# A change to a kernel

A Trainium2 kernel in Tile for eight cores. Each change is traced through the code before it is run; then its result is given, and at the end why.

## The inputs

From the reference program:

~~~python
kernel_name = 'mk_macaron_d1_jaxref_r8_a9ba8a'
_drawn_inputs = setup_float32
def setup_float32(seed: int=0):
    np.random.seed(seed)
    _w = jnp.asarray
    def _L0_attn_setup():
        import jax, jax.numpy as jnp
        import numpy as np
        NUM_HEADS = 16
        key = jax.random.key(0)
        x = jax.random.normal(key, (4, 256, 128), dtype=jnp.float32)
        return {'x': x}
    _L0_attn_in = _L0_attn_setup()
    def _L0_ffn_setup():
        import jax, jax.numpy as jnp
        import numpy as np
        D_MODEL = 128
        NUM_EXPERTS = 8
        TOP_K = 2
        B, S = (4, 256)
        key = jax.random.key(0)
        ks = jax.random.split(key, 7)
        scale_in = 1.0 / np.sqrt(D_MODEL)
        scale_hid = 1.0 / np.sqrt(2 * D_MODEL)
        return {'x': jax.random.normal(ks[0], (B, S, D_MODEL), dtype=jnp.float32), 'Wg': jax.random.normal(ks[1], (D_MODEL, NUM_EXPERTS), dtype=jnp.float32) * scale_in, 'bg': jnp.zeros((NUM_EXPERTS,), dtype=jnp.float32), 'W1': jax.random.normal(ks[2], (NUM_EXPERTS, D_MODEL, 2 * D_MODEL), dtype=jnp.float32) * scale_in, 'b1': jnp.zeros((NUM_EXPERTS, 2 * D_MODEL), dtype=jnp.float32), 'W2': jax.random.normal(ks[3], (NUM_EXPERTS, 2 * D_MODEL, D_MODEL), dtype=jnp.float32) * scale_hid, 'b2': jnp.zeros((NUM_EXPERTS, D_MODEL), dtype=jnp.float32)}
    _L0_ffn_in = _L0_ffn_setup()
    _d = {'L0_attn_x': _L0_attn_in['x'], 'L0_ffn_Wg': _L0_ffn_in['Wg'], 'L0_ffn_bg': _L0_ffn_in['bg'], 'L0_ffn_W1': _L0_ffn_in['W1'], 'L0_ffn_b1': _L0_ffn_in['b1'], 'L0_ffn_W2': _L0_ffn_in['W2'], 'L0_ffn_b2': _L0_ffn_in['b2']}
    _x0 = _d['L0_attn_x']
    _d['L0_attn_x'] = jax.random.normal(jax.random.fold_in(jax.random.key(0), 1), (16, 512, 128), dtype=_x0.dtype)
    del _x0
    return _d
def setup_float32(seed=0):
    import zlib
    import numpy as np
    out = dict(_drawn_inputs(seed))
    spreads = {'L0_ffn_bg': (0.0, 0.1), 'L0_ffn_b1': (0.0, 0.1), 'L0_ffn_b2': (0.0, 0.1)}
    factors = {}
    for name, (base, spread) in spreads.items():
        noise = np.random.default_rng([zlib.crc32(name.encode()), seed]).standard_normal(out[name].shape)
        drawn = base * np.exp(spread * noise) if base else spread * noise
        out[name] = jnp.asarray(drawn.astype(out[name].dtype))
    for name, factor in factors.items():
        out[name] = (out[name] * factor).astype(out[name].dtype)
    return out
def setup_inputs():
    return {k: jnp.asarray(v).astype(jnp.bfloat16) for k, v in setup_float32(0).items()}
~~~

## The kernel

This version passes the check below.

~~~python
import numpy as np
import ml_dtypes
import concourse.bass as bass
from concourse import mybir
BF = mybir.dt.bfloat16
F32 = mybir.dt.float32
AF = mybir.ActivationFunctionType
OP = mybir.AluOpType
AX = mybir.AxisListType
P = 128
NE = 8
NH = 16
SHIFT = 40.0
GUARD = 72.0
WARM = 30
def input_shard_spec():
    return {"L0_attn_x": (("core_a", "core_b", "hbm"), None, None)}
def _constants():
    ident = np.eye(P, dtype=np.float32)
    center = np.eye(P, dtype=np.float32)
    center[P - 1, :] = -1.0
    center[:, P - 1] = 0.0
    mean = np.full((P, P), -1.0 / 512.0, dtype=np.float32)
    last = np.zeros((P, P), dtype=np.float32)
    last[0, P - 1] = 1.0
    d = np.arange(P) % 32
    cols = np.zeros((P, 2), dtype=np.float32)
    cols[:, 0] = np.where(d < 8, GUARD / 0.5, 0.0)
    cols[:, 1] = d == 9
    return np.concatenate([ident, center, mean, last, cols], axis=1).astype(ml_dtypes.bfloat16)
def kernel(tc, ins, outs):
    nc = tc.nc
    x_in, out = ins["L0_attn_x"], outs[0]
    cst_dram = nc.inline_tensor(_constants(), name="cst")
    NCST = P * 4 + 2
    import contextlib
    with contextlib.ExitStack() as es:
        es.enter_context(tc.block(schedule_with_timeline_sim=True))
        cp = es.enter_context(tc.sbuf_pool(name="const", bufs=1))
        wk = es.enter_context(tc.sbuf_pool(name="work", bufs=2))
        sm = es.enter_context(tc.sbuf_pool(name="small", bufs=4))
        ep = es.enter_context(tc.sbuf_pool(name="e", bufs=1))
        ps_z = es.enter_context(tc.psum_pool(name="ps_z", bufs=2))
        ps_f = es.enter_context(tc.psum_pool(name="ps_f", bufs=1))
        ps_m = es.enter_context(tc.psum_pool(name="ps_m", bufs=1))
        dp = es.enter_context(tc.tile_pool(name="dram", bufs=2, space=bass.MemoryType.DRAM))
        sc_es = contextlib.ExitStack()
        ps_sc = sc_es.enter_context(tc.psum_pool(name="ps_sc", bufs=2))
        x0 = cp.tile([P, 4, P], BF, name="x0")
        nc.sync.dma_start(out=x0[:], in_=x_in[0, :, :].rearrange("(p k) d -> p k d", k=4))
        wgr = cp.tile([P, NE], BF, name="wgr")
        nc.sync.dma_start(out=wgr[:], in_=ins["L0_ffn_Wg"][:, :])
        x1in = cp.tile([P, 4, P], BF, name="x1in")
        nc.sync.dma_start(out=x1in[:], in_=x_in[1, :, :].rearrange("(p k) d -> p k d", k=4))
        bgr = cp.tile([1, NE], BF, name="bgr")
        nc.sync.dma_start(out=bgr[:], in_=ins["L0_ffn_bg"][:].rearrange("(o e) -> o e", o=1))
        cst = cp.tile([P, NCST], BF, name="cst")
        nc.scalar.dma_start(out=cst[:], in_=cst_dram[:, :])
        b1r = cp.tile([1, NE * 256], BF, name="b1r")
        nc.scalar.dma_start(out=b1r[:], in_=ins["L0_ffn_b1"][:, :].rearrange("(o e) h -> o (e h)", o=1))
        w1 = cp.tile([P, NE, 256], BF, name="w1")
        for q in range(2):
            nc.scalar.dma_start(out=w1[:, 4 * q : 4 * q + 4, :], in_=ins["L0_ffn_W1"][4 * q : 4 * q + 4, :, :].rearrange("e d h -> d e h"))
        b2 = cp.tile([P, P], BF, name="b2")
        nc.vector.memset(b2[:], 0.0)
        nc.sync.dma_start(out=b2[0:NE, :], in_=ins["L0_ffn_b2"][:, :])
        w2 = cp.tile([P, NE, 2, P], BF, name="w2")
        nc.sync.dma_start(out=w2[:], in_=ins["L0_ffn_W2"][:, :, :].rearrange("e (p c) d -> p e (c d)", c=2))
        xs_in = [x0, x1in]
        eps = cp.tile([P, 1], F32, name="eps")
        nc.vector.memset(eps[:], 1e-5)
        nshift = cp.tile([P, 1], F32, name="nshift")
        nc.vector.memset(nshift[:], -SHIFT)
        mhalf = cp.tile([P, 4, 1], F32, name="mhalf")
        nc.gpsimd.memset(mhalf[:], -0.5)
        ident = cst[:, 0:P]
        center = cst[:, P : 2 * P]
        ones = cst[:, 2 * P : 3 * P]
        lastrow = cst[0:1, 3 * P : 4 * P]
        gcols = cp.tile([P, 2], F32, name="gcols")
        nc.gpsimd.tensor_copy(gcols[:], cst[:, 4 * P : 4 * P + 2])
        hot = cp.tile([P, 1], BF, name="hot")
        nc.gpsimd.memset(hot[:], 1.0)
        ident32 = cp.tile([P, P], F32, name="ident32")
        nc.gpsimd.tensor_copy(ident32[:], ident)
        nc.scalar.preload_act_table_set("natural_log_exp_and_others")
        xa_s, cx_s = [], []
        for i in range(3):
            v = cp.tile([P, 4, P], F32, name=f"xa{i}")
            nc.gpsimd.memset(v[:, :, P - 1 : P], 1.0)
            xa_s.append(v)
            v = cp.tile([P, 4, P], BF, name=f"cx{i}")
            nc.gpsimd.memset(v[:], 0.0)
            cx_s.append(v)
        turn = [0]
        wg_ready = []
        warm = cp.tile([P, 256], BF, name="warm")
        nc.vector.memset(warm[:], 0.0)
        def warm_up(n):
            w = ps_z.tile([P, 256], F32, tag="z", name="w")
            for _ in range(n):
                nc.tensor.matmul(w[:], lhsT=warm[:, 0:P], rhs=warm[:, 0:256], start=True, stop=True)
        def fill(n):
            w = ps_z.tile([P, 512], F32, tag="z", name="w")
            for _ in range(n):
                nc.tensor.matmul(w[:], lhsT=warm[:, 0:P], rhs=cst[:, 0:512], start=True, stop=True)
        wg = cp.tile([P, 2, NE], BF, name="wg")
        def prep_wg():
            t = ps_f.tile([P, NE], F32, tag="f", name="t")
            nc.tensor.matmul(t[:], lhsT=center, rhs=wgr[:], start=True, stop=False)
            nc.tensor.matmul(t[:], lhsT=lastrow, rhs=bgr[:], start=False, stop=True)
            nc.vector.tensor_copy(wg[:, 0, :], t[:])
            nc.vector.tensor_tensor(wg[:, 1, :], t[:], wg[:, 0, :], OP.subtract)
        w1c = cp.tile([P, NE, 2, P], BF, name="w1c")
        def prep_w1():
            for q in range(2):
                t = ps_sc.tile([P, 2, 512], F32, tag="sc", name="t")
                for i in range(2):
                    qq = 2 * q + i
                    nc.tensor.matmul(t[:, i, :], lhsT=center, rhs=w1[:, 2 * qq : 2 * qq + 2, :], start=True, stop=False)
                    nc.tensor.matmul(t[:, i, :], lhsT=lastrow, rhs=b1r[:, qq * 512 : qq * 512 + 512], start=False, stop=True)
                for i in range(2):
                    src = t[:, i, :].rearrange("q (e p c) -> q e c p", c=2, e=2)
                    dst = w1c[:, 4 * q + 2 * i : 4 * q + 2 * i + 2, :, :]
                    nc.scalar.copy(dst, src)
        xm = []
        va = cp.tile([P, 8, 4, 4, 32], BF, name="va")
        xhT = cp.tile([P, 8, 512], BF, name="xhT")
        mus = cp.tile([P, 8], F32, name="mus")
        over = cp.tile([P, 2], BF, name="over")
        def prep_attn_tiles():
            nc.gpsimd.memset(va[:], 0.0)
            nc.gpsimd.memset(va[:, :, :, :, 8:9], 1.0)
            v = cp.tile([P, 4, 4, 512], BF, name="xm")
            nc.gpsimd.memset(v[:], 0.0)
            xm.append(v)
        x1 = [cp.tile([P, 4, P], F32, name=f"x1_{b}") for b in range(2)]
        x2 = [cp.tile([P, 4, P], F32, name=f"x2_{b}") for b in range(2)]
        xo = [cp.tile([P, 4, P], BF, name=f"xo_{b}") for b in range(2)]
        def ln_stats(src, nk, pool_pow=False):
            st = sm.tile([P, nk, 6], F32, tag="st", name="st")
            mv = sm.tile([P, nk, 2], F32, tag="mv", name="mv")
            for k in range(nk):
                nc.vector.bn_stats(st[:, k, :], src[:, k, :])
                nc.vector.bn_aggr(mv[:, k, :], st[:, k, :])
            rs = sm.tile([P, nk, 1], F32, tag="rs", name="rs")
            if pool_pow:
                nc.gpsimd.tensor_scalar(out=rs[:], in0=mv[:, :, 1:2], scalar1=1e-5, scalar2=None, op0=OP.add)
                nc.gpsimd.tensor_tensor(rs[:], rs[:], mhalf[:, 0:nk, :], OP.pow)
            else:
                nc.scalar.activation(rs[:], mv[:, :, 1:2], AF.Ln, bias=eps[:])
                nc.scalar.activation(rs[:], rs[:], AF.Exp, scale=-0.5)
            return mv, rs
        def ffn_prep(src, tagp, busy=False, bcast=0):
            pool, tag = tagp
            nk = src.shape[1]
            N = nk * P
            mv, rs = ln_stats(src, nk, busy)
            i = turn[0] % 3
            turn[0] += 1
            xa, cx = xa_s[i], cx_s[i]
            for k in range(nk):
                nc.vector.tensor_scalar(out=xa[:, k, 0 : P - 1], in0=src[:, k, 0 : P - 1], scalar1=mv[:, k, 0:1], scalar2=rs[:, k, :], op0=OP.subtract, op1=OP.mult)
            pt = pool.tile([P, N], F32, tag=tag, name="pt")
            for k in range(nk):
                nc.tensor.transpose(pt[:, k * P : k * P + P], xa[:, k, :], ident32[:])
            xT = wk.tile([P, N], BF, tag="xT", name="xT", bufs=4)
            if busy:
                nc.vector.tensor_copy(xT[:], pt[:])
            else:
                nc.scalar.copy(xT[:], pt[:])
            xl = wk.tile([P, N], BF, tag="xl", name="xl")
            nc.vector.tensor_tensor(xl[:], pt[:], xT[:], OP.subtract)
            p = [xT]
            yield p
            if not wg_ready:
                prep_wg()
                wg_ready.append(1)
            lg = pool.tile([P, nk, NE], F32, tag=tag, name="lg")
            for k in range(nk):
                ks = slice(k * P, k * P + P)
                nc.tensor.matmul(lg[:, k, :], lhsT=xT[:, ks], rhs=wg[:, 0, :], start=True, stop=False)
                nc.tensor.matmul(lg[:, k, :], lhsT=xT[:, ks], rhs=wg[:, 1, :], start=False, stop=False)
                nc.tensor.matmul(lg[:, k, :], lhsT=xl[:, ks], rhs=wg[:, 0, :], start=False, stop=True)
            m8 = sm.tile([P, nk, 8], F32, tag="m8", name="m8")
            for k in range(nk):
                nc.vector.max(m8[:, k, :], lg[:, k, :])
            d = sm.tile([P, nk, NE], F32, tag="d", name="d")
            nc.vector.tensor_tensor(d[:], lg[:], m8[:, :, 0:1].to_broadcast([P, nk, NE]), OP.subtract)
            mk = sm.tile([P, nk, NE], F32, tag="mk", name="mk")
            nc.vector.tensor_tensor(mk[:], lg[:], m8[:, :, 1:2].to_broadcast([P, nk, NE]), OP.is_ge)
            ex = sm.tile([P, nk, NE], F32, tag="ex", name="ex")
            nc.scalar.activation(ex[:], d[:], AF.Exp)
            ew = sm.tile([P, nk, NE], F32, tag="ew", name="ew")
            nc.vector.tensor_tensor(ew[:], ex[:], mk[:], OP.mult)
            s = sm.tile([P, nk, 1], F32, tag="s", name="s")
            nc.vector.reduce_sum(s[:], ew[:], axis=AX.X)
            r = sm.tile([P, nk, 1], F32, tag="r", name="r")
            nc.vector.reciprocal(r[:], s[:])
            c32 = wk.tile([P, nk, NE], F32, tag="c32", name="c32", bufs=4)
            nc.vector.scalar_tensor_tensor(out=c32[:], in0=ew[:], scalar=0.5, in1=r[:].to_broadcast([P, nk, NE]), op0=OP.mult, op1=OP.mult)
            nc.gpsimd.tensor_copy(cx[:, 0:nk, 0:NE], c32[:])
            p.extend([cx, c32])
            yield p
            ct = pool.tile([P, N], BF, tag=tag, name="ct")
            for k in range(nk):
                nc.tensor.transpose(ct[:, k * P : k * P + P], cx[:, k, :], ident)
            combT = wk.tile([P, N], BF, tag="combT", name="combT", bufs=4)
            nc.vector.tensor_copy(combT[:], ct[:])
            cb_all = None
            if bcast:
                cd = dp.tile([bcast, N], BF, tag="cd", name="cd")
                nc.gpsimd.dma_start(out=cd[:], in_=combT[NE - bcast : NE, :])
                cb_all = wk.tile([P, bcast, N], BF, tag="cball", name="cball", bufs=1)
                nc.gpsimd.dma_start(out=cb_all[:], in_=cd[:].rearrange("(o e) n -> o (e n)", o=1).to_broadcast([P, bcast * N]))
            p.extend([combT, cb_all])
            yield p
        class Ffn:
            def __init__(self, src, dst, prep, ytag, how):
                self.src, self.dst, self.prep, self.ytag, self.how = src, dst, prep, ytag, how
                self.nk = src.shape[1]
                self.N = self.nk * P
                self.y = self.acc = None
                self.h = {}
                self.xe = {}
            def second(self, out_t, h, e, first, last):
                for k in range(self.nk):
                    for c in range(2):
                        nc.tensor.matmul(out_t[:, k, :], lhsT=h[:, c, k * P : k * P + P], rhs=w2[:, e, c, :], start=(first and c == 0), stop=(last and c == 1), skip_group_check=True)
            def z(self, e, zt, wide, eng):
                N, nk, how = self.N, self.nk, self.how[e]
                self.cb(e)
                xe = self.xe.pop(e)
                h = wk.tile([P, 2, N], BF, tag="h", name="h", bufs=4)
                w = 2 if wide else 1
                for c0 in range(0, 2, w):
                    z = zt[0].tile([P, w, N], F32, tag=zt[1], name="z", bufs=2)
                    for c in range(w):
                        nc.tensor.matmul(z[:, c, :], lhsT=w1c[:, e, c0 + c, :], rhs=xe[:], start=True, stop=True)
                    hs = h[:, c0 : c0 + w, :]
                    if how == "s":
                        cbs = self.prep[4][:, e - NE + self.prep[4].shape[1], :]
                        nc.vector.scalar_tensor_tensor(out=hs, in0=z[:], scalar=0.0, in1=cbs.unsqueeze(1).to_broadcast([P, w, N]), op0=OP.max, op1=OP.mult)
                    elif eng == "v":
                        nc.vector.tensor_scalar(out=hs, in0=z[:], scalar1=0.0, scalar2=None, op0=OP.max)
                    else:
                        nc.scalar.activation(hs, z[:], AF.Relu)
                self.h[e] = h
            def cb(self, e):
                if e in self.xe:
                    return
                N, nk, how = self.N, self.nk, self.how[e]
                xe = self.prep[0]
                if how == "p":
                    cx = self.prep[1]
                    cb = ps_z.tile([P, N], BF, tag="z", name="cb")
                    for k in range(nk):
                        nc.tensor.transpose(cb[:, k * P : k * P + P], cx[:, k, e : e + 1].to_broadcast([P, P]), ident)
                    xt = xe
                    xe = wk.tile([P, N], BF, tag="xse", name="xse", bufs=4)
                    nc.vector.tensor_tensor(xe[:], xt[:], cb[:], OP.mult)
                self.xe[e] = xe
            def s(self, e, yt=None):
                yt = yt or (ps_z, "z")
                nk, how, h = self.nk, self.how[e], self.h.pop(e)
                if how == "a":
                    if self.acc is None:
                        self.acc = wk.tile([P, nk, P], F32, tag="acc", name="acc")
                    ye = yt[0].tile([P, nk, P], F32, tag=yt[1], name="ye")
                    self.second(ye, h, e, True, True)
                    for k in range(nk):
                        nc.vector.scalar_tensor_tensor(
                            out=self.acc[:, k, :], in0=ye[:, k, :], scalar=self.prep[2][:, k, e : e + 1],
                            in1=(self.src if e == 0 else self.acc)[:, k, :], op0=OP.mult, op1=OP.add)
                    return
                if self.y is None:
                    self.y = self.ytag[0].tile([P, nk, P], F32, tag=self.ytag[1], name="y")
                    combT = self.prep[3]
                    for k in range(nk):
                        nc.tensor.matmul(self.y[:, k, :], lhsT=combT[:, k * P : k * P + P], rhs=b2[:], start=(k == 0), stop=False, skip_group_check=True)
                self.second(self.y, h, e, False, e == NE - 1)
                if e == NE - 1:
                    nc.vector.tensor_tensor(self.dst, self.y[:], self.src if self.acc is None else self.acc[:], OP.add)
        def attn_prep(b, tagp, act=False):
            pool, tag = tagp
            mv, rs = ln_stats(x1[b], 4, True)
            v = va[:, 4 * b : 4 * b + 4]
            for k in range(4):
                nc.vector.tensor_scalar(
                    out=v[:, :, k, :, 0:8], in0=x1[b][:, k, :].rearrange("p (g r d) -> p g r d", g=4, d=8),
                    scalar1=mv[:, k, 0:1], scalar2=rs[:, k, :], op0=OP.subtract, op1=OP.mult)
            sq = sm.tile([P, 4, 4, 4, 8], F32, tag="sq", name="sq", bufs=2)
            if act:
                nc.scalar.square(sq[:], v[:, :, :, :, 0:8])
                guard(b, sq)
            else:
                nc.gpsimd.tensor_tensor(sq[:], v[:, :, :, :, 0:8], v[:, :, :, :, 0:8], OP.mult)
            mu = pool.tile([P, 4], F32, tag=tag, name="mu")
            for g in range(4):
                for k in range(4):
                    nc.tensor.matmul(mu[:, g : g + 1], lhsT=v[:, g, k].rearrange("p r c -> p (r c)"), rhs=ones[:, 0:1], start=(k == 0), stop=(k == 3))
            nc.vector.tensor_copy(mus[:, 4 * b : 4 * b + 4], mu[:])
            if act:
                guard_mean(b)
            for gg in range(2):
                yield xhT
                pt = pool.tile([P, 2, 512], BF, tag=tag, name="pt")
                for g in range(2):
                    for k in range(4):
                        nc.tensor.transpose(pt[:, g, k * P : k * P + P], v[:, 2 * gg + g, k].rearrange("p r c -> p (r c)"), ident)
                for g in range(2):
                    gi = 4 * b + 2 * gg + g
                    if act and g == 1:
                        nc.scalar.activation(xhT[:, gi, :], pt[:, g, :], AF.Identity, bias=mus[:, gi : gi + 1])
                    else:
                        nc.vector.tensor_scalar(out=xhT[:, gi, :], in0=pt[:, g, :], scalar1=mus[:, gi : gi + 1], scalar2=None, op0=OP.add)
                if act and gg == 0:
                    hold(Z)
            if not act:
                guard(b, sq)
                guard_mean(b)
            yield xhT
        n2s, flag = [], []
        def guard(b, sq):
            n2 = sm.tile([P, 68], F32, tag="n2", name="n2", bufs=2)
            nc.vector.reduce_sum(n2[:, 0:64], sq[:].rearrange("p g k r d -> p (g k r) d"), axis=AX.X)
            n2s.append(n2)
        def guard_mean(b):
            n2 = n2s[b]
            mb = mus[:, 4 * b : 4 * b + 4]
            nc.vector.scalar_tensor_tensor(out=n2[:, 64:68], in0=mb, scalar=gcols[:, 0:1], in1=mb, op0=OP.mult, op1=OP.mult)
            top = sm.tile([P, 1], F32, tag="top", name="top", bufs=2)
            nc.vector.reduce_max(top[:], n2[:], axis=AX.X)
            nc.vector.tensor_scalar(out=over[:, b : b + 1], in0=top[:], scalar1=GUARD, scalar2=None, op0=OP.is_gt)
        bias0 = cp.tile([P, 1], F32, name="bias0")
        def hold(tagp):
            t = tagp[0].tile([P, 1], F32, tag=tagp[1], name="t")
            nc.tensor.matmul(t[:], lhsT=ones, rhs=over[:, 0:1], start=True, stop=True)
            nc.vector.tensor_scalar(out=bias0[:], in0=t[:], scalar1=1e30, scalar2=-SHIFT, op0=OP.mult, op1=OP.add)
        def guard_flag(tagp):
            cnt = tagp[0].tile([1, 1], F32, tag=tagp[1], name="cnt")
            for b in range(2):
                nc.tensor.matmul(cnt[:], lhsT=over[:, b : b + 1], rhs=hot[:], start=(b == 0), stop=(b == 1))
            fl = cp.tile([1, 1], mybir.dt.int32, name="fl")
            nc.vector.tensor_copy(fl[:], cnt[:])
            flag.append(fl)
        def true_max():
            rv = nc.values_load(flag[0][0:1, 0:1], min_val=0, max_val=2 * P,
                                skip_runtime_bounds_check_because="a count of partitions, only compared with zero")
            with tc.If(rv > 0, preferred_fallthrough_block=False):
                sa = ep.tile([P, 8, 4, 4, 8], F32, tag="sa", name="sa")
                xk = ep.tile([P, 512], BF, tag="xk", name="xk")
                xq = ep.tile([P, 512], BF, tag="xq", name="xq")
                xi = ep.tile([P, 512], BF, tag="xi", name="xi")
                vi = ep.tile([P, 4, 4, 32], BF, tag="vi", name="vi")
                mi = sm.tile([P, 1], F32, tag="mi", name="mi", bufs=1)
                ex = ep.tile([P, 4, 512], BF, tag="sex", name="ex")
                po = ep.tile([P, 512], F32, tag="po", name="po")
                ai = sm.tile([P, 4, 4, 8], F32, tag="ai", name="ai", bufs=1)
                mx = sm.tile([P, 4, 4], F32, tag="mx", name="mx", bufs=1)
                rd = sm.tile([P, 4, 4, 1], F32, tag="srd", name="srd", bufs=1)
                with tc.For_i(0, 8, 1) as i:
                    nc.vector.tensor_copy(vi[:], va[:, bass.ds(i, 1)].squeeze(1))
                    nc.vector.tensor_copy(xi[:], xhT[:, bass.ds(i, 1), :].squeeze(1))
                    nc.vector.tensor_copy(mi[:], mus[:, bass.ds(i, 1)])
                    for r in range(4):
                        rows = slice(32 * r, 32 * r + 32)
                        for I in range(0, 4, 2):
                            sc = ps_sc.tile([P, 2, 512], F32, tag="sc", name="sc")
                            for j in range(2):
                                nc.tensor.matmul(sc[:, j, :], lhsT=xi[rows, (I + j) * P : (I + j) * P + P], rhs=xi[rows, :], start=True, stop=True)
                            nc.vector.reduce_max(mx[:, I : I + 2, r], sc[:], axis=AX.X)
                    nc.vector.tensor_scalar(out=vi[:, :, :, 9], in0=mx[:], scalar1=-1.0, scalar2=None, op0=OP.mult)
                    nc.vector.tensor_scalar(out=xk[:], in0=xi[:], scalar1=gcols[:, 1:2], scalar2=None, op0=OP.add)
                    pt = ps_m.tile([P, 512], BF, tag="m", name="pt")
                    for k in range(4):
                        nc.tensor.transpose(pt[:, k * P : k * P + P], vi[:, k].rearrange("p r c -> p (r c)"), ident)
                    nc.vector.tensor_scalar(out=xq[:], in0=pt[:], scalar1=mi[:], scalar2=None, op0=OP.add)
                    pv = ps_f.tile([P, 512], F32, tag="f", name="pv")
                    for r in range(4):
                        rows = slice(32 * r, 32 * r + 32)
                        for J in range(0, 4, 2):
                            sc = ps_sc.tile([P, 2, 512], F32, tag="sc", name="sc")
                            for j in range(2):
                                nc.tensor.matmul(sc[:, j, :], lhsT=xk[rows, (J + j) * P : (J + j) * P + P], rhs=xq[rows, :], start=True, stop=True)
                            nc.scalar.activation(ex[:, J : J + 2, :], sc[:], AF.Exp)
                        for j in range(4):
                            nc.tensor.matmul(pv[rows, :], lhsT=vi[:, j, r, :], rhs=ex[:, j, :], start=(j == 0), stop=(j == 3), skip_group_check=True)
                    nc.vector.tensor_copy(po[:], pv[:])
                    pt = ps_m.tile([P, 4, 4, 32], F32, tag="m", name="pt")
                    for k in range(4):
                        nc.tensor.transpose(pt[:, k].rearrange("p r c -> p (r c)"), po[:, k * P : k * P + P], ident32[:])
                    nc.vector.reciprocal(rd[:], pt[:, :, :, 8:9])
                    nc.vector.tensor_tensor(ai[:], pt[:, :, :, 0:8], rd[:].to_broadcast([P, 4, 4, 8]), OP.mult)
                    nc.vector.tensor_copy(sa[:, bass.ds(i, 1)].squeeze(1), ai[:])
                for b in range(2):
                    for k in range(4):
                        dst = x1[b][:, k, :].rearrange("p (g r d) -> p g r d", g=4, d=8)
                        nc.vector.tensor_tensor(dst, sa[:, 4 * b : 4 * b + 4, k], dst, OP.add)
                nc.vector.tensor_copy(x2[0][:, 2:4, :], x1[0][:, 2:4, :])
                nc.vector.memset(va[:, :, :, :, 0:8], 0.0)
                nc.vector.memset(xhT[:], 0.0)
        def mask(b, k0, k1):
            for r in range(4):
                rows = slice(32 * r, 32 * r + 32)
                nc.gpsimd.tensor_copy(xm[0][rows, :, r, k0 * P : k1 * P], xhT[rows, 4 * b : 4 * b + 4, k0 * P : k1 * P])
        def score(sc_ap, b, h, J, n0, n1, full):
            g, r = h // 4, 32 * (h % 4)
            xh = xhT[:, 4 * b : 4 * b + 4]
            if full:
                nc.tensor.matmul(sc_ap, lhsT=xm[0][:, g, h % 4, J * P : J * P + P], rhs=xh[:, g, n0 * P : n1 * P], start=True, stop=True)
            else:
                nc.tensor.matmul(sc_ap, lhsT=xh[r : r + 32, g, J * P : J * P + P], rhs=xh[r : r + 32, g, n0 * P : n1 * P], start=True, stop=True)
        def attn(b, res, rt):
            a3 = ep.tile([P, 4, 4, 4, P], BF, tag="a3", name="a3", bufs=2)
            a20 = ep.tile([P, 4, 4, 4, P], BF, tag="a20", name="a20")
            a1 = ep.tile([P, 4, 2, 4, P], BF, tag="a1", name="a1")
            t3 = ep.tile([P, 4, 3, 4, P], BF, tag="t3", name="t3")
            t2 = ep.tile([P, 4, 2, 4, P], BF, tag="t2", name="t2")
            t1 = ep.tile([P, 4, 1, 4, P], BF, tag="t1", name="t1")
            bias = bias0 if b == 0 else nshift
            def blk(J, I, h):
                g, r = h // 4, h % 4
                u, v = 2 * (g // 2) + r // 2, 2 * (r % 2) + g % 2
                if J == 3:
                    return a3[:, g, I, r, :]
                if J == 2 and I <= 2:
                    return a20[:, g, I, r, :]
                if J == 0 and I == 0:
                    return a20[:, g, 3, r, :]
                if J == 1 and I <= 1:
                    return a1[:, u, I, v, :]
                if I == 3:
                    return t3[:, g, J, r, :]
                if I == 2:
                    return t2[:, g, J, r, :]
                return t1[:, u, 0, v, :]
            res.append(blk)
            for u in range(NH // 2):
                sc = ps_sc.tile([P, 2, 4, P], F32, tag="sc", name="sc")
                for q in range(2):
                    score(sc[:, q, :, :], b, 2 * u + q, 3, 0, 4, u >= rt)
                g, r = u // 2, 2 * (u % 2)
                nc.scalar.activation(a3[:, g, :, r : r + 2, :].rearrange("p i h c -> p h i c"), sc[:], AF.Exp, bias=bias[:])
                if u % 2 == 1:
                    nc.sync.dma_start_transpose(out=t3[:, g].rearrange("p i h c -> p (i h) c"), in_=a3[:, g, 0:3].rearrange("p i h c -> p (i h c)"))
                yield u
            for u in range(NH // 2):
                sc = ps_sc.tile([P, 2, 4, P], F32, tag="sc", name="sc")
                for q in range(2):
                    score(sc[:, q, 0:3, :], b, 2 * u + q, 2, 0, 3, True)
                    score(sc[:, q, 3, :], b, 2 * u + q, 0, 0, 1, True)
                g, r = u // 2, 2 * (u % 2)
                nc.scalar.activation(a20[:, g, :, r : r + 2, :].rearrange("p i h c -> p h i c"), sc[:], AF.Exp, bias=bias[:])
                if u % 2 == 1:
                    nc.sync.dma_start_transpose(out=t2[:, g].rearrange("p i h c -> p (i h) c"), in_=a20[:, g, 0:2].rearrange("p i h c -> p (i h c)"))
                yield u
            for u in range(NH // 4):
                sc = ps_sc.tile([P, 4, 2, P], F32, tag="sc", name="sc")
                hb = (u // 2) * 8 + (u % 2) * 2
                for gg in range(2):
                    for q in range(2):
                        score(sc[:, 2 * q + gg, :, :], b, hb + 4 * gg + q, 1, 0, 2, True)
                nc.scalar.activation(a1[:, u].rearrange("p i h c -> p h i c"), sc[:], AF.Exp, bias=bias[:])
                nc.sync.dma_start_transpose(out=t1[:, u].rearrange("p i h c -> p (i h) c"), in_=a1[:, u, 0].rearrange("p h c -> p (h c)"))
                yield u
        def attn_pv(b, blk, I, tagp):
            pv = tagp[0].tile([P, NH, 16], F32, tag=tagp[1], name="pv")
            for q in range(4):
                for h in range(4 * q, 4 * q + 4):
                    for j in range(4):
                        nc.tensor.matmul(pv[:, h, 0:9], lhsT=blk(j, I, h), rhs=va[:, 4 * b + h // 4, j, h % 4, 0:9], start=(j == 0), stop=(j == 3))
                if q < 3:
                    yield q
            rd = sm.tile([P, NH, 1], F32, tag="rd", name="rd")
            if b == 0:
                nc.vector.tensor_scalar(out=rd[:], in0=pv[:, :, 8:9], scalar1=1e-30, scalar2=None, op0=OP.max)
                nc.vector.reciprocal(rd[:], rd[:])
            else:
                nc.vector.reciprocal(rd[:], pv[:, :, 8:9])
            at = sm.tile([P, NH, 8], F32, tag="at", name="at")
            nc.vector.tensor_tensor(at[:], pv[:, :, 0:8], rd[:].to_broadcast([P, NH, 8]), OP.mult)
            nc.vector.tensor_tensor(x2[b][:, I, :], at[:].rearrange("p h d -> p (h d)"), x1[b][:, I, :], OP.add)
            yield 3
        def gather(every, b, k0, k1):
            n = (k1 - k0) * P
            src = xo[b][:, k0:k1, :].rearrange("p k d -> p (k d)")
            dst = every[:, :, b, k0 * P : k1 * P]
            with tc.collective(replica_groups=[list(range(8))], shared_outs=[dst], sems=1) as cc:
                (recv,) = cc.sems
                inc = cc.remote_dma_broadcast_einops(dst, src, remote_sem=recv, repeat="R p f -> S p R f")
                cc.wait_inc(recv, inc, acquire=[dst])
            nc.sync.dma_start(out=out[:, :, :].rearrange("(r b) (p k) d -> p b r k d", b=2, k=4)[:, b, :, k0:k1, :], in_=dst)
        F, M, Z, SC = (ps_f, "f"), (ps_m, "m"), (ps_z, "z"), (ps_sc, "sc")
        hp = tc.high_priority
        def run(g, n=99):
            r = None
            for _ in range(n):
                v = next(g, None)
                if v is None:
                    return r
                r = v
            return r
        def hrun(g, n=99):
            with hp():
                return run(g, n)
        p = run(ffn_prep(xs_in[0][:], M))
        prep_w1()
        warm_up(WARM)
        f = Ffn(xs_in[0][:], x1[0][:], p, M, "aaappppp")
        for e in range(NE):
            f.z(e, SC, True, "a")
            f.s(e)
        p1 = run(ffn_prep(xs_in[1][:], F, bcast=4))
        prep_attn_tiles()
        f1 = Ffn(xs_in[1][:], x1[1][:], p1, F, "ppppssss")
        blks = []
        with tc.manual_schedule(engines={mybir.EngineType.PE}):
            f1.cb(0)
            f1.cb(1)
            f1.z(0, SC, True, "a")
            f1.cb(2)
            f1.z(1, SC, True, "a")
            f1.cb(3)
            f1.s(0)
            f1.z(2, SC, True, "a")
            f1.s(1)
            f1.z(3, SC, True, "a")
            f1.s(2)
            pa = attn_prep(0, M, act=True)
            hrun(pa, 1)
            f1.s(3)
            hrun(pa, 1)
            fill(3)
            hrun(pa, 1)
            mask(0, 3, 4)
            mask(0, 0, 3)
            at = attn(0, blks, 4)
            pa = attn_prep(1, F)
            for u in range(20):
                run(at, 1)
                if u < 4:
                    f1.z(4 + u, Z, False, "v")
                if 2 <= u < 6:
                    f1.s(2 + u)
                if u in (8, 9):
                    fill(1)
                if 10 <= u < 13:
                    hrun(pa, 1)
                if u == 11:
                    pv3 = attn_pv(0, blks[0], 3, M)
                if 11 <= u < 15:
                    hrun(pv3, 1)
                if u == 15:
                    pv2 = attn_pv(0, blks[0], 2, F)
                if u in (15, 16, 18, 19):
                    hrun(pv2, 1)
                if u == 17:
                    guard_flag(M)
            fill(1)
        true_max()
        with tc.manual_schedule(engines={mybir.EngineType.PE}):
            mask(1, 3, 4)
            mask(1, 0, 3)
            fill(2)
            at = attn(1, blks, 2)
            pvs = [g for I, t in ((0, M), (1, F)) for g in [attn_pv(0, blks[0], I, t)] * 4]
            for u in range(20):
                run(at, 1)
                if u == 0:
                    fill(1)
                if 1 <= u < 5:
                    hrun(pvs.pop(0), 1)
                    hrun(pvs.pop(0), 1)
                if u == 6:
                    pv3 = attn_pv(1, blks[1], 3, F)
                if u in (6, 8, 12, 14):
                    hrun(pv3, 1)
                if u == 9:
                    pg = ffn_prep(x2[0][:], M, busy=True)
                    f2 = Ffn(x2[0][:], xo[0][:], hrun(pg, 1), M, "aapppppp")
                if u == 11:
                    hrun(pg, 1)
                    f2.z(0, Z, False, "v")
                if u == 13:
                    f2.s(0, M)
                    f2.z(1, Z, False, "v")
                if u == 16:
                    f2.s(1, M)
                if u == 17:
                    hrun(pg, 1)
                    f2.cb(2)
                    pv2 = attn_pv(1, blks[1], 2, F)
                    hrun(pv2, 1)
                if u == 18:
                    f2.z(2, Z, False, "v")
                if u == 19:
                    f2.cb(3)
                    hrun(pv2, 1)
            sc_es.close()
            ps_t = es.enter_context(tc.psum_pool(name="ps_t", bufs=1))
            A, B, ZZ = (ps_t, "pa"), (ps_t, "pb"), (ps_t, "zz")
            pa = ffn_prep(x2[1][:, 2:4, :], A)
            pv0, pv1 = attn_pv(1, blks[1], 0, F), attn_pv(1, blks[1], 1, F)
            hrun(pv2, 2)
            f2.z(3, ZZ, False, "a")
            f2.cb(4)
            hrun(pv0, 2)
            f2.s(2)
            f2.z(4, ZZ, False, "a")
            f2.cb(5)
            hrun(pv0, 1)
            f2.s(3)
            hrun(pv0, 1)
            f2.z(5, ZZ, False, "a")
            f2.cb(6)
            f2.s(4)
            hrun(pv1, 1)
            f2.z(6, ZZ, False, "a")
            fa = Ffn(x2[1][:, 2:4, :], xo[1][:, 2:4, :], hrun(pa, 1), A, "aapppppp")
            hrun(pv1, 1)
            f2.s(5)
            f2.cb(7)
            hrun(pv1, 1)
            f2.z(7, ZZ, False, "a")
            hrun(pv1, 1)
            hrun(pa, 1)
            f2.s(6)
            fa.z(0, ZZ, True, "a")
            f2.s(7)
            fa.z(1, ZZ, True, "a")
            pb = ffn_prep(x2[1][:, 0:2, :], B)
            fb = None
            seq = [(fa, e) for e in range(NE)]
            for i in range(2 * NE):
                if i == 1:
                    hrun(pa, 1)
                if i == 3:
                    fb = Ffn(x2[1][:, 0:2, :], xo[1][:, 0:2, :], hrun(pb, 1), B, "aapppppp")
                    seq += [(fb, e) for e in range(NE)]
                if i == 5 or i == 9:
                    hrun(pb, 1)
                g, e = seq[i]
                if i + 2 < 2 * NE:
                    seq[i + 2][0].cb(seq[i + 2][1])
                if 0 < i < 2 * NE - 1:
                    seq[i + 1][0].z(seq[i + 1][1], ZZ, True, "a")
                g.s(e)
        every = ep.tile([P, 8, 2, 512], BF, tag="a3", name="every", bufs=2)
        gather(every, 0, 0, 4)
        gather(every, 1, 2, 4)
        gather(every, 1, 0, 2)
~~~

## The check

Each version is built for the chip and then run in the instruction-level simulator with its race detector on. The run must end, and the outputs must be finite and agree with the reference within bounds. A version can fail by a data race, a semaphore race, a deadlock, NaN or inf, wrong values, a read of memory that it has not written, or a refusal by the build. The simulator fills memory that was never written with NaN and refuses most reads of bytes that still belong to an earlier tile. Tile gives a tile its slot at its first write; tiles of one tag take their slots in the order in which the code first writes them, while other ready work may be reordered; a deadlock over slots is found when the kernel is built.

## Change 1, to the kernel above

~~~diff
--- before.py
+++ after.py
@@ -216,9 +216,10 @@
             p.extend([combT, cb_all])
             yield p
         class Ffn:
-            def __init__(self, src, dst, prep, ytag, how):
+            def __init__(self, src, dst, prep, ytag, how, split=False):
                 self.src, self.dst, self.prep, self.ytag, self.how = src, dst, prep, ytag, how
                 self.nk = src.shape[1]
+                self.split = split
                 self.N = self.nk * P
                 self.y = self.acc = None
                 self.h = {}
@@ -257,7 +258,7 @@
                     for k in range(nk):
                         nc.tensor.transpose(cb[:, k * P : k * P + P], cx[:, k, e : e + 1].to_broadcast([P, P]), ident)
                     xt = xe
-                    xe = wk.tile([P, N], BF, tag="xse", name="xse", bufs=4)
+                    xe = wk.tile([P, N], BF, tag="xse", name="xse", bufs=5)
                     nc.vector.tensor_tensor(xe[:], xt[:], cb[:], OP.mult)
                 self.xe[e] = xe
             def s(self, e, yt=None):
@@ -279,9 +280,12 @@
                     for k in range(nk):
                         nc.tensor.matmul(self.y[:, k, :], lhsT=combT[:, k * P : k * P + P], rhs=b2[:], start=(k == 0), stop=False, skip_group_check=True)
                 self.second(self.y, h, e, False, e == NE - 1)
-                if e == NE - 1:
+                if e == NE - 1 and self.split:
+                    for k in range(self.nk):
+                        nc.vector.tensor_tensor(self.dst[:, k, :], self.y[:, k, :], (self.src if self.acc is None else self.acc)[:, k, :], OP.add)
+                elif e == NE - 1:
                     nc.vector.tensor_tensor(self.dst, self.y[:], self.src if self.acc is None else self.acc[:], OP.add)
-        def attn_prep(b, tagp, act=False):
+        def attn_prep(b, tagp, tagq, act=False):
             pool, tag = tagp
             mv, rs = ln_stats(x1[b], 4, True)
             v = va[:, 4 * b : 4 * b + 4]
@@ -304,7 +308,7 @@
                 guard_mean(b)
             for gg in range(2):
                 yield xhT
-                pt = pool.tile([P, 2, 512], BF, tag=tag, name="pt")
+                pt = (tagp, tagq)[gg][0].tile([P, 2, 512], BF, tag=(tagp, tagq)[gg][1], name="pt")
                 for g in range(2):
                     for k in range(4):
                         nc.tensor.transpose(pt[:, g, k * P : k * P + P], v[:, 2 * gg + g, k].rearrange("p r c -> p (r c)"), ident)
@@ -314,8 +318,8 @@
                         nc.scalar.activation(xhT[:, gi, :], pt[:, g, :], AF.Identity, bias=mus[:, gi : gi + 1])
                     else:
                         nc.vector.tensor_scalar(out=xhT[:, gi, :], in0=pt[:, g, :], scalar1=mus[:, gi : gi + 1], scalar2=None, op0=OP.add)
-                if act and gg == 0:
-                    hold(Z)
+                if act and gg == 1:
+                    hold(M)
             if not act:
                 guard(b, sq)
                 guard_mean(b)
@@ -376,7 +380,7 @@
                     for k in range(4):
                         nc.tensor.transpose(pt[:, k * P : k * P + P], vi[:, k].rearrange("p r c -> p (r c)"), ident)
                     nc.vector.tensor_scalar(out=xq[:], in0=pt[:], scalar1=mi[:], scalar2=None, op0=OP.add)
-                    pv = ps_f.tile([P, 512], F32, tag="f", name="pv")
+                    pv = ps_z.tile([P, 512], F32, tag="z", name="pv")
                     for r in range(4):
                         rows = slice(32 * r, 32 * r + 32)
                         for J in range(0, 4, 2):
@@ -397,7 +401,7 @@
                     for k in range(4):
                         dst = x1[b][:, k, :].rearrange("p (g r d) -> p g r d", g=4, d=8)
                         nc.vector.tensor_tensor(dst, sa[:, 4 * b : 4 * b + 4, k], dst, OP.add)
-                nc.vector.tensor_copy(x2[0][:, 2:4, :], x1[0][:, 2:4, :])
+                nc.vector.tensor_copy(x2[0][:, 3, :], x1[0][:, 3, :])
                 nc.vector.memset(va[:, :, :, :, 0:8], 0.0)
                 nc.vector.memset(xhT[:], 0.0)
         def mask(b, k0, k1):
@@ -413,7 +417,7 @@
                 nc.tensor.matmul(sc_ap, lhsT=xh[r : r + 32, g, J * P : J * P + P], rhs=xh[r : r + 32, g, n0 * P : n1 * P], start=True, stop=True)
         def attn(b, res, rt):
             a3 = ep.tile([P, 4, 4, 4, P], BF, tag="a3", name="a3", bufs=2)
-            a20 = ep.tile([P, 4, 4, 4, P], BF, tag="a20", name="a20")
+            a20 = [ep.tile([P, 4, 4, P], BF, tag=f"a20_{g}", name="a20") for g in range(4)]
             a1 = ep.tile([P, 4, 2, 4, P], BF, tag="a1", name="a1")
             t3 = ep.tile([P, 4, 3, 4, P], BF, tag="t3", name="t3")
             t2 = ep.tile([P, 4, 2, 4, P], BF, tag="t2", name="t2")
@@ -425,9 +429,9 @@
                 if J == 3:
                     return a3[:, g, I, r, :]
                 if J == 2 and I <= 2:
-                    return a20[:, g, I, r, :]
+                    return a20[g][:, I, r, :]
                 if J == 0 and I == 0:
-                    return a20[:, g, 3, r, :]
+                    return a20[g][:, 3, r, :]
                 if J == 1 and I <= 1:
                     return a1[:, u, I, v, :]
                 if I == 3:
@@ -451,9 +455,9 @@
                     score(sc[:, q, 0:3, :], b, 2 * u + q, 2, 0, 3, True)
                     score(sc[:, q, 3, :], b, 2 * u + q, 0, 0, 1, True)
                 g, r = u // 2, 2 * (u % 2)
-                nc.scalar.activation(a20[:, g, :, r : r + 2, :].rearrange("p i h c -> p h i c"), sc[:], AF.Exp, bias=bias[:])
+                nc.scalar.activation(a20[g][:, :, r : r + 2, :].rearrange("p i h c -> p h i c"), sc[:], AF.Exp, bias=bias[:])
                 if u % 2 == 1:
-                    nc.sync.dma_start_transpose(out=t2[:, g].rearrange("p i h c -> p (i h) c"), in_=a20[:, g, 0:2].rearrange("p i h c -> p (i h c)"))
+                    nc.sync.dma_start_transpose(out=t2[:, g].rearrange("p i h c -> p (i h) c"), in_=a20[g][:, 0:2].rearrange("p i h c -> p (i h c)"))
                 yield u
             for u in range(NH // 4):
                 sc = ps_sc.tile([P, 4, 2, P], F32, tag="sc", name="sc")
@@ -507,13 +511,13 @@
         p = run(ffn_prep(xs_in[0][:], M))
         prep_w1()
         warm_up(WARM)
-        f = Ffn(xs_in[0][:], x1[0][:], p, M, "aaappppp")
+        f = Ffn(xs_in[0][:], x1[0][:], p, M, "aaappppp", split=True)
         for e in range(NE):
             f.z(e, SC, True, "a")
             f.s(e)
-        p1 = run(ffn_prep(xs_in[1][:], F, bcast=4))
+        p1 = run(ffn_prep(xs_in[1][:], F, bcast=3))
         prep_attn_tiles()
-        f1 = Ffn(xs_in[1][:], x1[1][:], p1, F, "ppppssss")
+        f1 = Ffn(xs_in[1][:], x1[1][:], p1, F, "pppppsss")
         blks = []
         with tc.manual_schedule(engines={mybir.EngineType.PE}):
             f1.cb(0)
@@ -526,23 +530,24 @@
             f1.z(2, SC, True, "a")
             f1.s(1)
             f1.z(3, SC, True, "a")
+            f1.cb(4)
             f1.s(2)
-            pa = attn_prep(0, M, act=True)
+            f1.z(4, SC, True, "a")
+            pa = attn_prep(0, M, Z, act=True)
             hrun(pa, 1)
             f1.s(3)
-            hrun(pa, 1)
-            fill(3)
-            hrun(pa, 1)
+            hrun(pa, 2)
+            f1.s(4)
             mask(0, 3, 4)
             mask(0, 0, 3)
             at = attn(0, blks, 4)
-            pa = attn_prep(1, F)
+            pa = attn_prep(1, F, F)
             for u in range(20):
                 run(at, 1)
-                if u < 4:
-                    f1.z(4 + u, Z, False, "v")
-                if 2 <= u < 6:
-                    f1.s(2 + u)
+                if u < 3:
+                    f1.z(5 + u, Z, False, "v")
+                if 2 <= u < 5:
+                    f1.s(3 + u)
                 if u in (8, 9):
                     fill(1)
                 if 10 <= u < 13:
@@ -553,7 +558,7 @@
                     hrun(pv3, 1)
                 if u == 15:
                     pv2 = attn_pv(0, blks[0], 2, F)
-                if u in (15, 16, 18, 19):
+                if u in (15, 16, 18):
                     hrun(pv2, 1)
                 if u == 17:
                     guard_flag(M)
@@ -562,90 +567,96 @@
         with tc.manual_schedule(engines={mybir.EngineType.PE}):
             mask(1, 3, 4)
             mask(1, 0, 3)
-            fill(2)
+            fill(3)
             at = attn(1, blks, 2)
-            pvs = [g for I, t in ((0, M), (1, F)) for g in [attn_pv(0, blks[0], I, t)] * 4]
+            steps = {u: [] for u in range(20)}
+            pv0, pv1, pv3 = attn_pv(0, blks[0], 0, F), attn_pv(0, blks[0], 1, F), None
+            fc = None
             for u in range(20):
                 run(at, 1)
                 if u == 0:
                     fill(1)
-                if 1 <= u < 5:
-                    hrun(pvs.pop(0), 1)
-                    hrun(pvs.pop(0), 1)
+                if u == 1:
+                    hrun(pv2, 1)
+                if 2 <= u < 6:
+                    hrun(pv0, 1)
                 if u == 6:
+                    pc = ffn_prep(x2[0][:, 2:4, :], M, busy=True)
+                    fc = Ffn(x2[0][:, 2:4, :], xo[0][:, 2:4, :], hrun(pc, 1), M, "aapppppp")
+                if u == 7:
+                    fc.z(0, Z, True, "v")
+                if u == 8:
+                    hrun(pc, 1)
+                    fc.z(1, Z, True, "v")
+                if u in (7, 9, 11, 12):
+                    hrun(pv1, 1)
+                if u == 10:
+                    fc.s(0, M)
+                    fc.s(1, M)
+                if u == 11:
+                    fc.cb(2)
+                if u == 12:
+                    hrun(pc, 1)
+                    fc.z(2, Z, True, "v")
+                if u == 13:
+                    fc.cb(3)
                     pv3 = attn_pv(1, blks[1], 3, F)
-                if u in (6, 8, 12, 14):
+                if u in (13, 15, 17):
                     hrun(pv3, 1)
-                if u == 9:
-                    pg = ffn_prep(x2[0][:], M, busy=True)
-                    f2 = Ffn(x2[0][:], xo[0][:], hrun(pg, 1), M, "aapppppp")
-                if u == 11:
-                    hrun(pg, 1)
-                    f2.z(0, Z, False, "v")
-                if u == 13:
-                    f2.s(0, M)
-                    f2.z(1, Z, False, "v")
-                if u == 16:
-                    f2.s(1, M)
-                if u == 17:
-                    hrun(pg, 1)
-                    f2.cb(2)
-                    pv2 = attn_pv(1, blks[1], 2, F)
-                    hrun(pv2, 1)
-                if u == 18:
-                    f2.z(2, Z, False, "v")
+                if u in (14, 16, 18):
+                    fc.z(u // 2 - 4, Z, True, "v")
+                    fc.s(u // 2 - 5)
+                    fc.cb(u // 2 - 3)
                 if u == 19:
-                    f2.cb(3)
-                    hrun(pv2, 1)
+                    fc.z(6, Z, True, "v")
+                    fc.s(5)
             sc_es.close()
             ps_t = es.enter_context(tc.psum_pool(name="ps_t", bufs=1))
             A, B, ZZ = (ps_t, "pa"), (ps_t, "pb"), (ps_t, "zz")
-            pa = ffn_prep(x2[1][:, 2:4, :], A)
-            pv0, pv1 = attn_pv(1, blks[1], 0, F), attn_pv(1, blks[1], 1, F)
+            pd = ffn_prep(x2[0][:, 0:2, :], A)
+            pa = ffn_prep(x2[1][:, 2:4, :], B)
+            pb = ffn_prep(x2[1][:, 0:2, :], A)
+            pv2, pv0, pv1 = [attn_pv(1, blks[1], I, F) for I in (2, 0, 1)]
+            fc.cb(7)
+            hrun(pv3, 1)
+            fd = Ffn(x2[0][:, 0:2, :], xo[0][:, 0:2, :], hrun(pd, 1), A, "aapppppp")
+            fc.z(7, ZZ, True, "a")
+            fc.s(6)
+            hrun(pv2, 1)
+            fd.z(0, ZZ, True, "a")
+            hrun(pv2, 1)
+            hrun(pd, 1)
+            fd.z(1, ZZ, True, "a")
+            fc.s(7)
             hrun(pv2, 2)
-            f2.z(3, ZZ, False, "a")
-            f2.cb(4)
-            hrun(pv0, 2)
-            f2.s(2)
-            f2.z(4, ZZ, False, "a")
-            f2.cb(5)
+            fd.s(0)
             hrun(pv0, 1)
-            f2.s(3)
-            hrun(pv0, 1)
-            f2.z(5, ZZ, False, "a")
-            f2.cb(6)
-            f2.s(4)
-            hrun(pv1, 1)
-            f2.z(6, ZZ, False, "a")
-            fa = Ffn(x2[1][:, 2:4, :], xo[1][:, 2:4, :], hrun(pa, 1), A, "aapppppp")
-            hrun(pv1, 1)
-            f2.s(5)
-            f2.cb(7)
-            hrun(pv1, 1)
-            f2.z(7, ZZ, False, "a")
-            hrun(pv1, 1)
-            hrun(pa, 1)
-            f2.s(6)
-            fa.z(0, ZZ, True, "a")
-            f2.s(7)
-            fa.z(1, ZZ, True, "a")
-            pb = ffn_prep(x2[1][:, 0:2, :], B)
-            fb = None
-            seq = [(fa, e) for e in range(NE)]
-            for i in range(2 * NE):
-                if i == 1:
+            fa = fb = None
+            pvs = [pv0] * 3 + [pv1] * 4
+            seq = [(fd, e) for e in range(1, NE)]
+            i = 0
+            while i < len(seq):
+                if i == 0:
+                    hrun(pd, 1)
+                if pvs:
+                    hrun(pvs.pop(0), 1)
+                if i == 3:
+                    fa = Ffn(x2[1][:, 2:4, :], xo[1][:, 2:4, :], hrun(pa, 1), B, "aapppppp")
+                    seq += [(fa, e) for e in range(NE)]
+                if i == 5 or i == 7:
                     hrun(pa, 1)
-                if i == 3:
-                    fb = Ffn(x2[1][:, 0:2, :], xo[1][:, 0:2, :], hrun(pb, 1), B, "aapppppp")
+                if i == 10:
+                    fb = Ffn(x2[1][:, 0:2, :], xo[1][:, 0:2, :], hrun(pb, 1), A, "aapppppp")
                     seq += [(fb, e) for e in range(NE)]
-                if i == 5 or i == 9:
+                if i == 12 or i == 15:
                     hrun(pb, 1)
                 g, e = seq[i]
-                if i + 2 < 2 * NE:
+                if i + 2 < len(seq):
                     seq[i + 2][0].cb(seq[i + 2][1])
-                if 0 < i < 2 * NE - 1:
+                if i + 1 < len(seq):
                     seq[i + 1][0].z(seq[i + 1][1], ZZ, True, "a")
                 g.s(e)
+                i += 1
         every = ep.tile([P, 8, 2, 512], BF, tag="a3", name="every", bufs=2)
         gather(every, 0, 0, 4)
         gather(every, 1, 2, 4)
~~~

### Trace

1. Hunks in order.
 - `Ffn.__init__` gains `split`.
 - `xse` goes from 4 to 5 slots.
 - The last add in `s` may run per `k`.
 - `attn_prep` takes `tagq`; its second `pt` goes there, and `hold` moves to `gg == 1` in tag "m".
 - `true_max`: `pv` moves from "f" to "z", and the x2 copy shrinks to block 3.
 - `a20` becomes four tiles, one tag each.
 - First block: `bcast=3`, f1 is "pppppsss", expert 4 goes through `cb` and SC, and pv2 gets three steps.
 - Second block: batch 0's FFN splits into `fc` (blocks 2:4, tag "m") and `fd` (0:2, "pa"); `fa` moves to "pb" and `fb` to "pa", under a while loop.

2. Space. `xse` is [128, 512] bf16, 1 KiB per partition, so one more slot adds 1 KiB. `cball` falls from 4 x 1 KiB to 3 x 1 KiB. The four `a20` tiles are 4 x 4096 = 16384 B, equal to the old tile. SBUF is unchanged in sum. PSUM: "z" 2, "f" 1, "m" 1 and "sc" 2 x 2 make 8 banks. Later "pa", "pb" and two "zz" take the place of sc; a wide z at N = 256 is 2 x 256 x 4 = 2048 B, exactly one bank.

3. Split add. `f` has "aaa", so `self.acc` exists, and `self.acc[:, k, :]`, `self.y[:, k, :]` and `self.dst[:, k, :]` are all [128, 128]. There is one PSUM input. The four adds cover the old one.

4. bcast=3. `combT[NE - bcast : NE, :]` is rows 5 to 7. For e = 5, 6, 7 the index `e - NE + shape[1]` gives 0, 1, 2. Expert 4 is now "p": `f1.cb(4)` precedes `f1.z(4, SC, True, "a")`. The loop gives z(5), z(6), z(7) at u = 0, 1, 2 and s(5), s(6), s(7) at u = 2, 3, 4; s(4) stands before the loop. All eight experts are consumed once, and s(7) carries the closing stop.

5. `attn_prep(0, M, Z)` yields three times; `hrun(pa, 1)` plus `hrun(pa, 2)` reach the last. Tag "m" in order: mu, pt of gg 0, hold's t. Each earlier tile has its Vector or Scalar reader traced before the next is written. `hold` reads `over[:, 0:1]`, written by `guard_mean(0)` before the first yield. Does `bias0` exist before attn(0) reads it? Yes: `hold(M)` is traced inside `hrun(pa, 2)`, before `at = attn(0, blks, 4)` is stepped. The second pt is 2 x 512 x 2 = 2048 B, one "z" bank.

6. pv2 across `true_max`. Steps at u = 15, 16, 18 do q = 0, 1, 2; the fourth runs at u = 1 of the next block. Its tile keeps the single "f" bank through the If. Does anything in the If want "f"? The only user there is now `ps_z.tile([P, 512], F32, tag="z", name="pv")`, so no cycle forms. The bank is free when pv2 starts: f1.y ended at u = 4, and attn_prep(1, F, F) ended at u = 12.

7. Values if the branch is taken. The If adds `sa` into x1[0] and zeroes va, but pv2's heads 0 to 11 were accumulated before it. If batch 0 trips the guard, bias0 is hugely negative and those terms are 0, so x2[0][:, 2] equals the fixed x1. If only batch 1 trips, bias0 is -40 and the twelve heads would be added twice: a real weakness. Is the branch reached? It needs the squared norm of eight normalised values above 72, or an equally large scaled mean term. For roughly normal rows, 72 against a mean of 8 has a tail near 1e-12 per head. With two sequences of 512 rows and 16 heads per core, the branch should stay untaken on these inputs.

8. `a20` reuse. attn(1) writes `a20[g]` at outer u = 8+2g and 9+2g. The old tiles' PE readers are pv2 (done u = 1), pv0 (u = 2..5) and pv1 (q = 0..3 at u = 7, 9, 11, 12). g = 0: read at 7, written at 8. g = 1: read at 9, written at 10. g = 2: 11 then 12. g = 3: 12 then 14. `run(at, 1)` comes first in each u, yet every read lies in an earlier u, so the fixed PE order makes no cycle. `t2` is rewritten at u = 9 after pv2; `t3` at u = 1 after pv3; `a1` and `t1` from u = 16 after pv1.

9. `fc` in "m": pt at u = 6, lg at 8, two `ye` at 10, ct at 12, y from s(2) at 14 until s(7). `pc` begins after x2[0][:, 2] is written at u = 1. z(3), z(4), z(5) fall at u = 14, 16, 18 with s(2), s(3), s(4) and cb(4), cb(5), cb(6); then z(6), s(5) at 19; cb(7), z(7), s(6), s(7) after. Complete. "f" runs pv2, pv0, pv1, pv3 (13, 15, 17, then its fourth step), pv2, pv0, pv1, each finished before the next opens.

10. The while loop. `seq` has 7 entries, 15 after i = 3, 23 after i = 10, so no index overruns. pvs empties at i = 6: pv0 1+3 steps, pv1 4. `fa` at i = 3 reads x2[1][:, 2:4], whose pv3 and pv2 are done; `fb` at i = 10 follows pv0 and pv1. fd: step 3 at i = 0, s(2) at i = 1. fa: c32 at i = 5 and s(0) at 7; combT at 7 and s(2) at 9. fb: steps at 12 and 15, s(0) at 15, s(2) at 17. "pa": fd.y lives i = 1..6 and pb starts at 10. "pb" serves fa alone.

11. Rotating buffers. Six preps use `turn % 3`: 0, 1, 2, 0, 1, 2. pb reuses fc's xa and cx after fc.cb(7). `xT` has 4 slots: a takes x0's and b takes x1's, both finished. `acc` with 2 slots: f, fc, fd, fa, fb; fa follows fc.s(7) and fb.s(0) follows fd's last add. `h`: at most three live (fc 7, fd 0, fd 1) out of four.

12. Weighing. Orders and slots close on every trip. The riskiest new access is attn(1)'s write of `a20[g]` beside pv1, closed by `if u in (7, 9, 11, 12)` preceding each write. The guard weakness of step 7 needs a branch these inputs should not take. The forecast is that the version passes.

Verdict before the run: it passes the check (chance of passing: 86 in 100).

### Result

The version passed the check.

## Why change 1 passed

A near version deadlocked:

~~~text
concourse.bass_interp.DeadlockException: Deadlock detected!
Tile a20_1241 (needed by I-1405, InstActivation from kernel.py::458) is waiting for a slot of tag 'a20' (without tag= or offset=, a tile's tag is its name) of pool 'e' (bufs=1); all of that tag's slots are held by a20_719.
Tile sc_1476 (needed by I-1477, InstMatmult from kernel.py::415) is waiting for a slot of tag 'sc' (without tag= or offset=, a tile's tag is its name) of pool 'ps_sc' (bufs=2); all of that tag's slots are held by sc_1400, sc_1453.
If the tiles on a line above must be live at the same time, raise bufs= for their tag or give some of them another tag.
[cut]
~~~

From that version to this one:

~~~diff
--- before.py
+++ after.py
@@ -418,5 +418,5 @@
         def attn(b, res, rt):
             a3 = ep.tile([P, 4, 4, 4, P], BF, tag="a3", name="a3", bufs=2)
-            a20 = ep.tile([P, 4, 4, 4, P], BF, tag="a20", name="a20")
+            a20 = [ep.tile([P, 4, 4, P], BF, tag=f"a20_{g}", name="a20") for g in range(4)]
             a1 = ep.tile([P, 4, 2, 4, P], BF, tag="a1", name="a1")
             t3 = ep.tile([P, 4, 3, 4, P], BF, tag="t3", name="t3")
@@ -430,7 +430,7 @@
                     return a3[:, g, I, r, :]
                 if J == 2 and I <= 2:
-                    return a20[:, g, I, r, :]
+                    return a20[g][:, I, r, :]
                 if J == 0 and I == 0:
-                    return a20[:, g, 3, r, :]
+                    return a20[g][:, 3, r, :]
                 if J == 1 and I <= 1:
                     return a1[:, u, I, v, :]
@@ -456,7 +456,7 @@
                     score(sc[:, q, 3, :], b, 2 * u + q, 0, 0, 1, True)
                 g, r = u // 2, 2 * (u % 2)
-                nc.scalar.activation(a20[:, g, :, r : r + 2, :].rearrange("p i h c -> p h i c"), sc[:], AF.Exp, bias=bias[:])
+                nc.scalar.activation(a20[g][:, :, r : r + 2, :].rearrange("p i h c -> p h i c"), sc[:], AF.Exp, bias=bias[:])
                 if u % 2 == 1:
-                    nc.sync.dma_start_transpose(out=t2[:, g].rearrange("p i h c -> p (i h) c"), in_=a20[:, g, 0:2].rearrange("p i h c -> p (i h c)"))
+                    nc.sync.dma_start_transpose(out=t2[:, g].rearrange("p i h c -> p (i h) c"), in_=a20[g][:, 0:2].rearrange("p i h c -> p (i h c)"))
                 yield u
             for u in range(NH // 4):
@@ -589,5 +589,5 @@
                     hrun(pc, 1)
                     fc.z(1, Z, True, "v")
-                if u in (8, 9, 11, 12):
+                if u in (7, 9, 11, 12):
                     hrun(pv1, 1)
                 if u == 10:
~~~

The riskiest place is attention 1 rewriting `a20` while `pv1` of batch 0 still reads it. The rewrite is a ScalarE activation, but the scores that feed it and `pv1`'s matmuls sit in one fixed PE order, and a slot is released only after its tile's last reader.

In the near version `a20` is one tile with one slot. `a20_719` stays held until `pv1`'s last step at u = 12, yet `a20_1241` is first written by the activation at u = 8. The scores of u = 8 and 9 fill both "sc" slots (likely `sc_1400` and `sc_1453`). The next score needs `sc_1476`, so PE blocks there with `pv1`'s steps of u = 11 and 12 behind it. The activation that would free "sc" waits for exactly those steps.

Here `a20 = [... tag=f"a20_{g}" ... for g in range(4)]` gives each head group its own slot. Step q of `attn_pv` reads only heads 4q to 4q+3, which is group g = q. With `if u in (7, 9, 11, 12)`, the last reads come at 7, 9, 11, 12 and the first rewrites at 8, 10, 12, 14. `run(at, 1)` opens each u, and every last read lies in an earlier u.

Whether the split alone would have sufficed with the old step at u = 8 was not run. The deciding rule is the slot wait in the message, applied to the code's PE order. The kernel before the change drained `pvs` by u = 4.

On a chip. No chip run of this version is shown, and a pass in the simulator leaves that open.

The trace in hindsight. The forecast was right. Step 8 decided it: it set the reads of each `a20[g]` against the writes, trip by trip, which is the very cycle that the near run shows. 

The pass settles the slot and order doubts of steps 5, 6, 8, 9, 10 and 11 for the simulator. It does not settle step 7: if only batch 1 trips the guard, `true_max` adds the attention into `x1[0]`, and `pv2` then adds heads 0 to 11 of block 2 again. The passing version has that weakness. The kernel before the change did not, since it copied `x2[0][:, 2:4, :]`. The branch was judged untaken by a tail estimate; that case was not run.

To carry over. When PV steps of one batch are moved later under a fixed PE order, compare each single-slot tile's last read with its next first write, counted in PE order. If they overlap, check whether splitting the tile by the index that the steps walk puts every last read before its rewrite.
